# A change to a kernel

A Trainium2 kernel in Tile. Each change is traced through the code before it is run; then its result is given, and at the end why.

## The inputs

From the reference program:

~~~python
kernel_name = 'mk_flamingo_gated_d2_seqx_r4_3807a4'
~~~

The reference program's inputs, by name, type and shape:

~~~text
x: float32 [16, 256, 256]
ctx_1024: float32 [16, 256, 256]
g_xattn: float32 [2]
g_ffn: float32 [2]
L0_xattn_Wq: float32 [256, 256]
L0_xattn_bq: float32 [256]
L0_xattn_Wk: float32 [256, 256]
L0_xattn_bk: float32 [256]
L0_xattn_Wv: float32 [256, 256]
L0_xattn_bv: float32 [256]
L0_xattn_Wo: float32 [256, 256]
L0_xattn_bo: float32 [256]
L0_ffn_gate_w: float32 [8, 256]
L0_ffn_w1: float32 [8, 256, 896]
L0_ffn_w2: float32 [8, 896, 256]
L0_ffn_w3: float32 [8, 256, 896]
L1_xattn_Wq: float32 [256, 256]
L1_xattn_bq: float32 [256]
L1_xattn_Wk: float32 [256, 256]
L1_xattn_bk: float32 [256]
L1_xattn_Wv: float32 [256, 256]
L1_xattn_bv: float32 [256]
L1_xattn_Wo: float32 [256, 256]
L1_xattn_bo: float32 [256]
L1_ffn_router_weight: float32 [16, 256]
L1_ffn_e_bias: float32 [16]
L1_ffn_gate_w: float32 [16, 128, 256]
L1_ffn_up_w: float32 [16, 128, 256]
L1_ffn_down_w: float32 [16, 256, 128]
L1_ffn_sh_gate_w: float32 [256, 256]
L1_ffn_sh_up_w: float32 [256, 256]
L1_ffn_sh_down_w: float32 [256, 256]
~~~

## The kernel

This version passes the check below. Parts that the changes do not touch are left out, as marked.

~~~python
import math
from contextlib import ExitStack
import concourse.bass as bass
import concourse.tile as tile
from concourse import mybir
from concourse.masks import make_identity
from concourse._compat import with_exitstack
F32 = mybir.dt.float32
F16 = mybir.dt.float16
BF16 = mybir.dt.bfloat16
I32 = mybir.dt.int32
U32 = mybir.dt.uint32
AF = mybir.ActivationFunctionType
ALU = mybir.AluOpType
AX = mybir.AxisListType
PSUM = bass.MemoryType.PSUM
DRAM = bass.MemoryType.DRAM
P = 128
B, S, D = 16, 256, 256
NH, DH = 16, 16
NT = B * S // P
E0, F0, CAP = 8, 896, 80
FC = F0 // P
CR = 256
# ... lines 25 to 28 left out
PG = 256
GB = (8, 8)
NPA = tuple(4 * g + 16 for g in GB)
NPG = sum(NPA)
SEGE = (1, 3, 5, 7, 9, 11, 13, 14, 15)
WS = 64.0
EPS = 1e-5
TCK = dict(schedule_with_timeline_sim=True)
HP = 300
PB = (2, 1, 2, 2, 1)
EX, EX2 = 3, 2
WA, WB, WE = 0.5, 1.0, 0.5
SEG = 2
NB = 3
NV = 3
NX = 7
M0 = 9
MQ = 33
SH0 = 27
SHQ = 2
PL = (1, 1)
LA = 3
NX16 = 4
PX = 4
F1 = (4, 4, 5, 5, 6, 6, 7, 7, 8, 12, 13, 13, 14, 14, 15, 15, 16, 16, 17, 18)
PGQ = 12
W0 = 19
class Net:
    def __init__(self, ctx, tc, t):
        self.ctx, self.tc, self.nc, self.t = ctx, tc, tc.nc, t
        nc = self.nc
        self.cp = ctx.enter_context(tc.tile_pool(name="cp", bufs=1))
        self.dp = ctx.enter_context(tc.tile_pool(name="dp", bufs=1, space=DRAM))
        cp = self.cp
        self.ident = cp.tile([P, P], F32, tag="ident", name="ident")
        make_identity(nc, self.ident)
        self.identh = cp.tile([P, P], F16, tag="identh", name="identh")
        nc.vector.tensor_copy(self.identh, self.ident)
        self.negh = cp.tile([P, 8], F32, tag="negh", name="negh")
        nc.vector.memset(self.negh, -0.5)
        graw = cp.tile([P, 4], F32, tag="graw", name="graw")
        nc.sync.dma_start(graw, t["g"])
        self.tg = cp.tile([P, 4], F32, tag="tg", name="tg")
        nc.scalar.activation(self.tg, graw, AF.Tanh)
        self.tgw = cp.tile([P, 4], F32, tag="tgw", name="tgw")
        nc.vector.tensor_scalar(self.tgw, self.tg, 1.0 / WS, None, ALU.mult)
        self.x1q, self.scq = [], []
        self.X, self.crs, self.env, self.st, self.cnt = {}, {}, {}, {}, {}
        self.sx = None
    def tl(self, tag, shape, dt, name, bufs=1, sxb=1):
        n = self.cnt[tag] = self.cnt.get(tag, -1) + 1
        if self.sx is not None and n % 2:
            return self.sx.tile(shape, dt, tag=tag, name=name, bufs=sxb)
        return (self.pp if tag == "PT" else self.sp).tile(shape, dt, tag=tag, name=name, bufs=bufs)
    def dma(self, out, in_):
        return self.nc.sync.dma_start(out, in_)
    def rowsof(self, ap, b):
        return ap[b * S : b * S + S].rearrange("(t p) d -> p t d", p=P)
    def load_x(self, b, src):
        x = self.xp.tile([P, 2, D], F32, tag="X", name=f"X_{b}_{src.name if hasattr(src, 'name') else id(src)}")
        self.dma(x, src if len(src.shape) == 3 else self.rowsof(src, b))
        self.X[b] = x
    def fill(self, dst, r0, r1, c=1280):
        for r in range(r0, r1, c):
            n = min(c, r1 - r) // P
            self.dma(dst[r : r + n * P].rearrange("(c p) d -> p c d", p=P), self.zf.unsqueeze(1).broadcast_to([P, n, 2 * D]))
    def setup_moe(self):
        nc, cp, t = self.nc, self.cp, self.t
        self.tri = cp.tile([P, 2, P], BF16, tag="tri", name="tri")
        nc.vector.memset(self.tri, 1.0)
        nc.gpsimd.affine_select(self.tri[:, 0, :], self.tri[:, 0, :], pattern=[[1, P]], compare_op=ALU.is_ge, fill=0.0, base=0, channel_multiplier=-1)
        self.io8 = cp.tile([P, E0], F32, tag="io8", name="io8")
        nc.gpsimd.iota(self.io8, pattern=[[1, E0]], base=0, channel_multiplier=0, allow_small_or_imprecise_dtypes=True)
        g0 = cp.tile([P, 2, E0], F32, tag="g0", name="g0")
        nc.sync.dma_start(g0, t["gateT"].rearrange("(c p) e -> p c e", p=P))
        self.gT0 = cp.tile([P, 2, 2, E0], F16, tag="gT0", name="gT0")
        nc.scalar.activation(self.gT0[:, 0], g0, AF.Copy, scale=WS)
        nc.vector.scalar_tensor_tensor(self.gT0[:, 1], g0, WS, self.gT0[:, 0], ALU.mult, ALU.subtract)
        self.zb = cp.tile([P, B, 2, 2], F32, tag="zb", name="zb")
        nc.gpsimd.iota(self.zb.rearrange("p b i k -> p (b i k)"), pattern=[[P, 4 * B]], base=0, channel_multiplier=1, allow_small_or_imprecise_dtypes=True)
        self.rows = cp.tile([P, B, 2, 2], I32, tag="rows", name="rows")
        self.rowg = cp.tile([P, B, 2, 2], I32, tag="rowg", name="rowg")
        self.cw = cp.tile([P, B, 2, 2], F32, tag="cw", name="cw")
        self.XS0 = self.dp.tile([T0 + E0 * B * CAP, 2 * D], F16, tag="XS0", name="XS0")
        self.YD = self.dp.tile([P + E0 * B * CAP, D], F32, tag="YD", name="YD")
        self.WD = [[self.dp.tile([P, 6, D], F16, tag=f"WD{e}_{f}", name=f"WD{e}_{f}") for f in range(FC)] for e in range(E0)]
        self.dma(self.YD[:P], self.zf.bitcast(F32))
    def setup_moe1(self):
        nc, cp, t = self.nc, self.cp, self.t
        V = nc.vector
        rr = cp.tile([P, 2, E1], F32, tag="rr", name="rr")
        nc.sync.dma_start(rr, t["rwT"].rearrange("(c p) e -> p c e", p=P))
        self.rT = cp.tile([P, 2, 2, E1], F16, tag="rT", name="rT")
        nc.scalar.activation(self.rT[:, 0], rr, AF.Copy, scale=WS)
        V.scalar_tensor_tensor(self.rT[:, 1], rr, WS, self.rT[:, 0], ALU.mult, ALU.subtract)
        self.eb = cp.tile([P, E1], F32, tag="eb", name="eb")
        nc.sync.dma_start(self.eb, t["ebias"])
        self.io16 = cp.tile([P, E1], F32, tag="io16", name="io16")
        nc.gpsimd.iota(self.io16, pattern=[[1, E1]], base=0, channel_multiplier=0, allow_small_or_imprecise_dtypes=True)
        self.pidx = cp.tile([P, 1], F32, tag="pidx", name="pidx")
        nc.gpsimd.iota(self.pidx, pattern=[[1, 1]], base=0, channel_multiplier=1, allow_small_or_imprecise_dtypes=True)
        self.gtie = cp.tile([P, 2, NG, NG], F32, tag="gtie", name="gtie")
        V.memset(self.gtie, 1.0)
        nc.gpsimd.affine_select(self.gtie[:, 0], self.gtie[:, 0], pattern=[[1, NG], [-1, NG]], compare_op=ALU.is_ge, fill=0.0, base=-1, channel_multiplier=0)
        nc.gpsimd.affine_select(self.gtie[:, 1], self.gtie[:, 1], pattern=[[-1, NG], [1, NG]], compare_op=ALU.is_ge, fill=0.0, base=-1, channel_multiplier=0)
        self.cw1 = cp.tile([P, NT, K1], F32, tag="cw1", name="cw1")
        self.rows1 = cp.tile([P, NT, K1], I32, tag="rows1", name="rows1")
        self.pst = cp.tile([P, 4, E1], F32, tag="pst", name="pst")
        V.memset(self.pst, 0.0)
        self.XN1 = self.dp.tile([NT * P, 2 * D], F16, tag="XN1", name="XN1")
        self.XS1 = self.dp.tile([NPG * PG, 2 * D], F16, tag="XS1", name="XS1")
        self.Y1 = self.dp.tile([NPG * PG, D], F32, tag="Y1", name="Y1")
        self.WD1 = self.dp.tile([E1, P, 3, 2, D], F16, tag="WD1", name="WD1")
        self.pid, self.todo = {}, []
    def setup_dram(self):
        dp = self.dp
        self.DR1 = [dp.tile([2, 3, D, S], F16, tag=f"DR1_{b}", name=f"DR1_{b}") for b in range(B)]
        self.VD1, self.X1D, self.X2D, self.X3D = ([dp.tile([P, 2, D], F32, tag=f"{n}_{b}", name=f"{n}_{b}") for b in range(B)] for n in ("VD1", "X1D", "X2D", "X3D"))
        self.zf = self.cp.tile([P, 2 * D], F16, tag="zf", name="zf")
        self.nc.vector.memset(self.zf, 0.0)
    def ln(self, x, nm, n=2):
        nc, sp = self.nc, self.sp
        st = sp.tile([P, n, 6], F32, tag="lnst", name=f"lnst_{nm}")
        mv = sp.tile([P, n, 2], F32, tag="lnmv", name=f"lnmv_{nm}")
        for i in range(n):
            nc.vector.bn_stats(st[:, i, :], x[:, i, :])
            nc.vector.bn_aggr(mv[:, i, :], st[:, i, :])
        ve = sp.tile([P, n], F32, tag="lnve", name=f"lnve_{nm}")
        nc.vector.tensor_scalar(ve, mv[:, :, 1], EPS, None, ALU.add)
        rs = sp.tile([P, n], F32, tag="lnrs", name=f"lnrs_{nm}")
        nc.gpsimd.tensor_tensor(rs, ve, self.negh[:, :n], ALU.pow)
        xn = sp.tile([P, n, D], F32, tag="lnxn", name=f"lnxn_{nm}")
        for i in range(n):
            nc.vector.tensor_scalar(xn[:, i, :], x[:, i, :], mv[:, i, 0:1], rs[:, i : i + 1], ALU.subtract, ALU.mult)
        return xn
    def split16(self, src, tag, nm, bufs=1):
        nc = self.nc
        s16 = self.tl(tag, [P, 2, 2, D], F16, f"{tag}_{nm}", bufs)
        nc.scalar.activation(s16[:, :, 0, :], src, AF.Copy)
        nc.gpsimd.tensor_tensor(s16[:, :, 1, :], src, s16[:, :, 0, :], ALU.subtract)
        return s16
    def to_t(self, s16, tag, nm, bufs=1):
        dst = self.tl(tag, [P, 4, S], F16, f"{tag}_{nm}", bufs)
        for i in range(2):
            self.nc.sync.dma_start_transpose(dst[:, :, i * P : i * P + P], s16[:, i].rearrange("p h d -> p (h d)"))
        return dst
    def logits(self, pl, xT, w):
        for i in range(2):
            k = 0
            for cc in range(2):
                for a, x in ((0, 0), (1, 0), (0, 1)):
                    self.nc.tensor.matmul(pl[:, i, :], xT[:, 2 * a + cc, i * P : i * P + P], w[:, x, cc, :], start=k == 0, stop=k == 5)
                    k += 1
    def route0(self, b):
        nc, sp, psp = self.nc, self.sp, self.psM
        V = nc.vector
        nm = f"r0_{b}"
        x16 = self.split16(self.ln(self.X.pop(b), nm), "x16", nm, NX16)
        yield
        xT = self.to_t(x16, "xT", nm)
        yield
        pl = psp.tile([P, 2, E0], F32, tag="psm", name=f"pl_{nm}")
        self.logits(pl, xT, self.gT0)
        mx = sp.tile([P, 2], F32, tag="rmx", name=f"mx_{nm}")
        V.tensor_reduce(mx, pl, AX.X, ALU.max)
        pe = sp.tile([P, 2, E0], F32, tag="rpe", name=f"pe_{nm}")
        V.tensor_tensor(pe, pl, mx.unsqueeze(2).broadcast_to([P, 2, E0]), ALU.subtract)
        nc.scalar.activation(pe, pe, AF.Exp, scale=1.0 / WS)
        sm = sp.tile([P, 2], F32, tag="rsm", name=f"sm_{nm}")
# ... lines 198 to 200 left out
        v8 = sp.tile([P, 2, 8], F32, tag="rv8", name=f"v8_{nm}")
        i8 = sp.tile([P, 2, 8], U32, tag="ri8", name=f"i8_{nm}")
# ... lines 203 to 205 left out
        ix = sp.tile([P, 2, 2], F32, tag="rix", name=f"ix_{nm}")
        V.tensor_copy(ix, i8[:, :, :2])
        mk = sp.tile([P, 2, 2, E0], F32, tag="rmk", name=f"mk_{nm}")
        for i in range(2):
            V.tensor_tensor(mk[:, i], self.io8.unsqueeze(1).broadcast_to([P, 2, E0]), ix[:, i, :].unsqueeze(2).broadcast_to([P, 2, E0]), ALU.is_equal)
        mb = sp.tile([P, 2, E0], BF16, tag="rmb", name=f"mb_{nm}")
        V.tensor_tensor(mb, mk[:, :, 0, :], mk[:, :, 1, :], ALU.add)
        yield
        pc = psp.tile([P, 2, E0], F32, tag="psm", name=f"pc_{nm}")
# ... lines 215 to 217 left out
        cnt = sp.tile([P, 2, E0], F32, tag="rcn", name=f"cnt_{nm}")
        V.tensor_copy(cnt, pc)
        kp = sp.tile([P, 2, E0], F32, tag="rkp", name=f"kp_{nm}")
        V.scalar_tensor_tensor(kp, cnt, float(CAP), mb, ALU.is_le, ALU.mult)
        V.tensor_tensor(kp, kp, cnt, ALU.mult)
        pk = sp.tile([P, 2, 2], F32, tag="rpk", name=f"pk_{nm}")
# ... lines 224 to 226 left out
        kk = sp.tile([P, 2, 2], F32, tag="rkk", name=f"kk_{nm}")
# ... lines 228 to 232 left out
        if thr < CAP:
            V.tensor_scalar(pk, pk, float(thr), float((E0 - 1) * CR), ALU.is_gt, ALU.mult)
            V.tensor_tensor(ix, ix, pk, ALU.add)
        V.scalar_tensor_tensor(ix, ix, float(T0 + b * CAP + c0 * (E0 - 1) * CR - 1), self.zb[:, b], ALU.add, ALU.subtract)
        V.tensor_tensor(ix, ix, kk, ALU.mult)
        V.tensor_tensor(ix, ix, self.zb[:, b], ALU.add)
# ... lines 239 to 241 left out
        for i in range(2):
            for k in range(2):
                self.scq.append((self.XS0, self.rows[:, b, i, k : k + 1], x16[:, i], "scatter0"))
    def drain(self, n):
        for i in range(n):
            if self.scq:
                self.scatter(*self.scq.pop(0))
            yield
    def scatter(self, dst, idx, src, group):
        inst = self.nc.gpsimd.indirect_dma_start(out=dst, out_offset=bass.IndirectOffsetOnAxis(ap=idx, axis=0), in_=src.rearrange("p h d -> p (h d)"), in_offset=None)
        self.tc.declare_no_dep(inst.ins, group=group, reason="scatters write distinct rows")
        self.tc.add_to_no_dep_group(group, inst.ins)
        self.tc.declare_no_dep(inst.ins, group=group.replace("scatter", "load"), reason="blocks are loaded once all of their rows are written")
    def combine0(self, b):
        nc = self.nc
        self.load_x(b, self.X1D[b])
        x = self.X[b]
        n = P + E0 * CR * (((b + 1) * CAP - 1) // CR + 1)
        yield
        for i in range(2):
            for k in range(2):
                g = self.sp.tile([P, D], F32, tag="cg", name=f"cg_{b}_{i}_{k}", bufs=3)
                nc.gpsimd.indirect_dma_start(out=g, out_offset=None, in_=self.YD[:n], in_offset=bass.IndirectOffsetOnAxis(ap=self.rowg[:, b, i, k : k + 1], axis=0))
                nc.vector.scalar_tensor_tensor(x[:, i], g, self.cw[:, b, i, k : k + 1], x[:, i], ALU.mult, ALU.add)
                yield
    def glu(self, pu, hT, sl, silu=False):
        nc = self.nc
        if silu:
            nc.scalar.activation(sl, pu[:, 0], AF.Silu, scale=1.0 / WS)
            nc.vector.scalar_tensor_tensor(sl, pu[:, 1], 1.0 / WS, sl, ALU.mult, ALU.mult)
        else:
            nc.scalar.activation(sl, pu[:, 0], AF.Tanh, scale=0.5 / WS)
            nc.vector.scalar_tensor_tensor(sl, sl, 1.0, pu[:, 0], ALU.add, ALU.mult)
            nc.vector.scalar_tensor_tensor(sl, sl, 0.5 / WS / WS, pu[:, 1], ALU.mult, ALU.mult)
        nc.scalar.activation(hT[:, 0], sl, AF.Copy)
        nc.gpsimd.tensor_tensor(hT[:, 1], sl, hT[:, 0], ALU.subtract)
    def moe0(self):
        nc, tc, t = self.nc, self.tc, self.t
        V = nc.vector
        with ExitStack() as c:
            sp = c.enter_context(tc.tile_pool(name="m0", bufs=2, side="right", reuse_waits="tile"))
            seq = [(ch, e, f) for ch in range(NC0) for e in range(E0) for f in range(FC)]
            raws, w13, w2, xg = {}, {}, {}, {}
            def load_raw(n):
                if n < E0 * FC:
                    ch, e, f = seq[n]
                    r = sp.tile([P, 3, D], F32, tag="raw", name=f"raw_{n}")
                    for i, k in enumerate(("w1", "w3")):
                        self.dma(r[:, i].rearrange("p (c j) -> p c j", j=P), t[k][e, :, f * P : f * P + P].rearrange("(c p) j -> p c j", p=P))
                    self.dma(r[:, 2], t["w2"][e, f * P : f * P + P, :])
                    raws[n] = r
            def load_w(n):
# ... lines 294 to 296 left out
                a = w13[n] = sp.tile([P, 2, 2, D], F16, tag="w13", name=f"w13_{n}", bufs=LA + 2)
                b = w2[n] = sp.tile([P, 2, D], F16, tag="w2", name=f"w2_{n}", bufs=FC + LA + 2)
# ... lines 299 to 304 left out
                nc.scalar.activation(a[:, 0], r[:, :2], AF.Copy, scale=WS)
                V.scalar_tensor_tensor(a[:, 1], r[:, :2], WS, a[:, 0], ALU.mult, ALU.subtract)
                nc.scalar.activation(b[:, 0], r[:, 2], AF.Copy, scale=WS)
                V.scalar_tensor_tensor(b[:, 1], r[:, 2], WS, b[:, 0], ALU.mult, ALU.subtract)
                self.dma(wd[:, :4], a.rearrange("p a n d -> p (a n) d"))
                self.dma(wd[:, 4:], b)
            def load_x(n):
                if n < len(seq) and seq[n][2] == 0:
                    ch, e, f = seq[n]
                    x = xg[ch, e] = sp.tile([P, 4, CR], F16, tag="xg", name=f"xg_{ch}_{e}")
                    r0 = T0 + (ch * E0 + e) * CR
                    i = nc.sync.dma_start_transpose(x, self.XS0[r0 : r0 + CR])
                    tc.add_to_no_dep_group("load0", i.ins)
            def up(n, hT):
                ch, e, f = seq[n]
                w, x = w13.pop(n), xg[ch, e]
                pu = self.psU.tile([P, 2, CR], F32, tag="pu", name=f"pu0_{n}")
                for i in range(2):
                    k = 0
                    for cc in range(2):
                        for a, h in ((0, 0), (0, 1), (1, 0)):
                            nc.tensor.matmul(pu[:, i], w[:, a, i, cc * P : cc * P + P], x[:, 2 * h + cc], start=k == 0, stop=k == 5)
                            k += 1
                sl = sp.tile([P, CR], F32, tag="sl", name=f"sl0_{n}")
                self.glu(pu, hT[:, :, f], sl)
            def down(n0, hT):
                ch, e, f = seq[n0]
                py = self.psY.tile([P, 2, D], F32, tag="pu", name=f"py0_{n0}")
                m = 0
                for j in range(2):
                    k = 0
                    for f in range(FC):
                        for a, h in ((0, 0), (0, 1), (1, 0)):
                            nc.tensor.matmul(py[:, j], hT[:, a, f, j * P : j * P + P], w2[n0 + f][:, h, :], start=k == 0, stop=k == 3 * FC - 1)
                            k += 1
                            m += 1
                            if m % 6 == 0 and m < 6 * FC:
                                yield
                for f in range(FC):
                    w2.pop(n0 + f)
                ys = sp.tile([P, 2, D], F32, tag="ys", name=f"ys0_{n0}")
                nc.scalar.activation(ys, py, AF.Copy, scale=1.0 / WS)
                r0 = P + (ch * E0 + e) * CR
                self.dma(self.YD[r0 : r0 + CR].rearrange("(c p) d -> p c d", p=P), ys)
                yield
# ... lines 350 to 356 left out
            for n in range(len(seq) + FC):
                load_raw(n + LA + 2)
                load_w(n + LA)
                if n % FC == 0:
                    load_x(n + FC)
                    hp = hT if n else None
                    if n < len(seq):
                        hT = sp.tile([P, 2, FC, CR], F16, tag="hT", name=f"hT0_{n}")
                    dn = down(n - FC, hp) if n else None
                if n < len(seq):
                    up(n, hT)
                yield
                if dn:
                    next(dn)
                yield
    def route1(self, b):
        nc, sp = self.nc, self.sp
        nm = f"r1_{b}"
        x = self.X.pop(b)
        self.dma(self.X2D[b], x)
        x16 = self.split16(self.ln(x, nm), "x16", nm, NX16)
        self.dma(self.XN1[b * S : b * S + S].rearrange("(t p) d -> p t d", p=P), x16.rearrange("p t h d -> p t (h d)"))
        yield
        xT = self.to_t(x16, "xT", nm)
        yield
        pl = self.psM.tile([P, 2, E1], F32, tag="psm", name=f"pl_{nm}")
        self.logits(pl, xT, self.rT)
        if not self.x1q:
            self.sc1 = sp.tile([P, 2 * SEG, E1], F32, tag="gsc", name=f"sc_{nm}")
        nc.scalar.activation(self.sc1[:, 2 * len(self.x1q) : 2 * len(self.x1q) + 2], pl, AF.Exp, scale=-1.0 / WS)
        self.x1q.append(x16)
        yield
        if b in SEGE:
            q, self.x1q = self.x1q, []
            yield from self.place1(sp, self.psM, 2 * (b + 1) - 2 * len(q), q)
    def place1(self, sp, psp, t0, q):
        nc = self.nc
        V = nc.vector
        n = 2 * len(q)
        nm = f"g1_{t0}"
        def tl(shape, tag, dt=F32):
            return sp.tile(shape, dt, tag=f"g{tag}", name=f"{tag}_{nm}", bufs=1)
        sc = self.sc1[:, :n]
        V.tensor_scalar(sc, sc, 1.0, None, ALU.add)
        V.reciprocal(sc, sc)
        sb = tl([P, n, E1], "sb")
        V.tensor_tensor(sb, sc, self.eb.unsqueeze(1).broadcast_to([P, n, E1]), ALU.add)
        s4 = sb.rearrange("p t (g c) -> p t g c", c=4)
        a = tl([P, 6, n, NG], "a")
        s2 = sb.rearrange("p t (g h c) -> p (t g) h c", h=2, c=2)
        ap = a.rearrange("p k t g -> p k (t g)")
        for h in range(2):
            V.tensor_tensor(ap[:, 2 * h], s2[:, :, h, 0], s2[:, :, h, 1], ALU.max)
            V.tensor_tensor(ap[:, 2 * h + 1], s2[:, :, h, 0], s2[:, :, h, 1], ALU.min)
        V.tensor_tensor(ap[:, 4], ap[:, 0], ap[:, 2], ALU.max)
        V.tensor_tensor(ap[:, 5], ap[:, 0], ap[:, 2], ALU.min)
        V.tensor_tensor(ap[:, 1], ap[:, 1], ap[:, 3], ALU.max)
        V.tensor_tensor(ap[:, 5], ap[:, 5], ap[:, 1], ALU.max)
        V.tensor_tensor(ap[:, 4], ap[:, 4], ap[:, 5], ALU.add)
        gs = a[:, 4]
        yield
        c = tl([P, 2, n, NG * NG], "c")
        gj = gs.unsqueeze(2).broadcast_to([P, n, NG, NG])
        gi = gs.unsqueeze(3).broadcast_to([P, n, NG, NG])
# ... lines 421 to 425 left out
        V.tensor_scalar(a[:, 1], a[:, 0], 2.0, None, ALU.is_lt)
        ms = tl([P, n, E1], "ms")
        V.tensor_tensor(ms.rearrange("p t (g c) -> p t g c", c=4), s4, a[:, 1].unsqueeze(3).broadcast_to([P, n, NG, 4]), ALU.mult)
        V.tensor_scalar(ms, ms, 0.0, None, ALU.add)
        yield
        v8 = tl([P, n, 8], "v8")
        i8 = tl([P, n, 8], "i8", U32)
        for i in range(n):
            V.max(v8[:, i], ms[:, i])
            V.max_index(i8[:, i], v8[:, i], ms[:, i])
        ix = tl([P, n, K1], "ix")
        V.tensor_copy(ix, i8[:, :, :K1])
        em = tl([P, n, K1, E1], "em")
# ... lines 439 to 445 left out
        pc = psp.tile([P, n + 1, E1], F32, tag="psm", name=f"pc_{nm}")
# ... lines 447 to 465 left out
        need, npn, lo, hi, base, d, u, z = (st[:, i] for i in range(8))
# ... lines 467 to 499 left out
    def make_proj(self, L, idx, tp, after=None):
        nc, t, wp, sp = self.nc, self.t, self.wp, self.sp
        whl = wp.tile([P, 2, len(idx), 2, D], F16, tag=f"whl{L}", name=f"whl{L}")
        raws = {}
        for i in idx:
            raws[i] = tp.tile([P, 2, D], F32, tag=f"wraw{L}{i}", name=f"wraw{L}_{i}")
# ... lines 506 to 508 left out
        bqkv = wp.tile([P, 3, 2], F32, tag=f"bqkv{L}", name=f"bqkv{L}")
# ... lines 510 to 514 left out
        bo = tp.tile([1, D], F32, tag=f"bo{L}", name=f"bo{L}")
        self.dma(bo, t[f"bo{L}"])
        bob = wp.tile([64, D + P], F16, tag=f"bob{L}", name=f"bob{L}")
# ... lines 518 to 520 left out
        pb = self.psM.tile([P, 512], F32, tag="psm", name=f"pb{L}")
# ... lines 522 to 528 left out
    def proj(self, L, ps, wi, xh, xl):
        w = self.env[L][0][wi]
        for oc in range(2):
            n = 0
            for kc in range(2):
                for a, x in ((0, xh), (0, xl), (1, xh)):
                    self.nc.tensor.matmul(ps[:, oc, :], w[:, a, kc, oc * P : oc * P + P], x[:, kc, :], start=n == 0, stop=n == 5)
                    n += 1
            yield
    def split_qk(self, L, ps, wi, dr, nm):
        nc, sp = self.nc, self.sp
        bqkv = self.env[L][1]
        qb = sp.tile([P, 2, S], F32, tag="qb", name=f"qb_{nm}")
# ... lines 542 to 549 left out
        h = sp.tile([P, 2, 2, S], F16, tag="st2", name=f"st2_{nm}")
# ... lines 551 to 555 left out
    def load_ctx(self, b):
        if b < B and b not in self.crs:
            self.crs[b] = self.xp.tile([P, 2, S], F32, tag="cr", name=f"cr_{b}", bufs=2)
            self.dma(self.crs[b], self.t["ctxT"].rearrange("(c p) s -> p c s", p=P)[:, :, b * S : b * S + S])
    def ctx_split(self, b):
        nc = self.nc
        self.load_ctx(b)
        self.load_ctx(b + 1)
        cr = self.crs.pop(b)
        ch = self.sp.tile([P, 2, S], F16, tag="ch", name=f"ch_{b}")
        cl = self.sp.tile([P, 2, S], F16, tag="cl", name=f"cl_{b}")
        nc.scalar.activation(ch, cr, AF.Copy)
        nc.gpsimd.tensor_tensor(cl, cr, ch, ALU.subtract)
        return ch, cl
    def kv(self, L, b, c, dr, VZ):
# ... lines 571 to 573 left out
        pk = self.psM.tile([P, 2, S], F32, tag="psm", name=f"pk{L}_{b}")
        yield from self.proj(L, pk, 1, ch, cl)
        self.split_qk(L, pk, 1, dr, f"k{L}_{b}")
        pv = self.psM.tile([P, 2, S], F32, tag="psm", name=f"pv{L}_{b}")
# ... lines 578 to 591 left out
    def kv1(self, b):
        yield from self.kv(1, b, self.cst.pop(b), self.DR1[b], None)
    def attn_setup(self):
        nc, tc, t = self.nc, self.tc, self.t
        self.setup_dram()
        self.wp = wp = self.ctx2.enter_context(tc.tile_pool(name="wp", bufs=1))
        self.xp = self.ctx2.enter_context(tc.tile_pool(name="xp", bufs=NX))
        self.sp = self.ctx2.enter_context(tc.tile_pool(name="sp", bufs=2))
        self.pp = self.qx.enter_context(tc.tile_pool(name="pp", bufs=4))
        self.dq = self.ctx2.enter_context(tc.tile_pool(name="dq", bufs=3, space=DRAM))
        self.psT = self.px.enter_context(tc.tile_pool(name="psT", bufs=PB[0], space=PSUM))
        self.psA = self.px.enter_context(tc.tile_pool(name="psA", bufs=PB[1], space=PSUM))
        self.psM = self.px.enter_context(tc.tile_pool(name="psM", bufs=PB[2], space=PSUM))
        with tc.tile_pool(name="tp", bufs=1, side="right", reuse_waits="tile") as tp:
            self.load_x(0, t["x"])
            self.make_proj(0, (1, 0, 2, 3), tp, lambda i: self.load_ctx(0))
            self.rope = wp.tile([P, 3, S], F32, tag="rope", name="rope")
# ... lines 609 to 614 left out
            self.mk = mk = wp.tile([P, 2, P], F32, tag="mk", name="mk")
# ... lines 616 to 619 left out
            self.nmk = nmk = wp.tile([P, 3, P], F32, tag="nmk", name="nmk")
# ... lines 621 to 624 left out
            for i in range(NV):
                vz = self.pp.tile([P, 2, NH, 32], F32, bufs=1, tag=f"vz{i}", name=f"vz_{i}")
# ... lines 627 to 631 left out
            one = tp.tile([2, 8, S], F16, tag="one", name="one")
            nc.gpsimd.memset(one, 1.0)
            for i in range(NB):
                qk = self.pp.tile([113, 2, 8, S], F16, bufs=1, tag=f"qk{i}", name=f"qk_{i}")
# ... lines 636 to 638 left out
    def stage_a(self, L, b, fill):
        nc, sp = self.nc, self.sp
        it = L * B + b
        QK, VZ = self.QKb[it % NB], self.VZb[it % NV]
        dr = self.DR1[b] if L else self.dq.tile([2, 3, D, S], F16, tag="dr", name=f"dr_{b}")
# ... lines 644 to 652 left out
        xT = self.to_t(self.split16(self.ln(self.X[b], f"a{L}_{b}"), "a16", f"{L}_{b}"), "aT", f"{L}_{b}")
# ... lines 654 to 658 left out
        pq = self.psM.tile([P, 2, S], F32, tag="psm", name=f"pq{L}_{b}")
# ... lines 660 to 666 left out
    def stage_b(self, L, b):
        nc, tc, sp = self.nc, self.tc, self.sp
        QK, VZ = self.st[L * B + b]
        def score(hp, hf, qc, n):
            return QK[64 * hf : 64 * hf + 48, 0, hp, qc * P : qc * P + P], QK[64 * hf : 64 * hf + 48, 1, hp, :n]
        for gr in range(2):
            nm = sp.tile([P, 2, 2, 4], F32, tag="nm", name=f"nm{L}_{b}_{gr}")
            for qc in range(2):
                n = P if L == 1 and qc == 0 else S
                nh = 2 * S // n
                for h2 in range(4 // nh):
                    ss = [self.psE.tile([P, nh, n], F32, tag="pss", name=f"s{L}_{b}_{gr}_{qc}_{h2}_{hf}") for hf in range(2)]
# ... lines 679 to 682 left out
                    for hf in range(2):
# ... lines 684 to 686 left out
                        jk = sp.tile([P, S], BF16, tag="jk", name=f"jk{L}_{b}_{gr}_{qc}_{h2}_{hf}")
# ... lines 688 to 694 left out
            m16 = sp.tile([P, 2, 8], F16, tag="m16", name=f"m16{L}_{b}_{gr}")
            nc.vector.tensor_scalar(m16, nm.rearrange("p c f h -> p c (f h)"), -1.0 if L else 1.0, None, ALU.mult)
            pm = self.psM.tile([8, 2, P], F16, tag="psm", name=f"pm{L}_{b}_{gr}")
            for qc in range(2):
                nc.tensor.transpose(pm[:, qc, :], m16[:, qc], self.identh)
            mt = sp.tile([8, S], F16, tag="mt", name=f"mt{L}_{b}_{gr}")
# ... lines 701 to 705 left out
    def stage_c(self, L, b):
        nc, sp = self.nc, self.sp
        QK, VZ = self.st[L * B + b]
        def score(g, j, kc, q0):
            r0 = 64 * (j // 2)
            return QK[r0 : r0 + 49, 1, 2 * g + j % 2, kc * P : kc * P + P], QK[r0 : r0 + 49, 0, 2 * g + j % 2, q0:]
        OT = [None, None]
        PTs = {}
        av = [None]
        def avm(g):
            if g % 2 == 0:
                av[0] = self.psA.tile([P, 2, S], F32, tag="psa", name=f"av{L}_{b}_{g}")
            a = av[0]
            for kc in range(2):
                q0 = P if L == 1 and kc == 1 else 0
                for j in range(4):
                    nc.tensor.matmul(a[32 * j : 32 * j + 32, g % 2, q0:], VZ[:, kc, 8 * (j // 2) + 2 * g + j % 2, :], PTs[g, kc][:, j, q0:], start=kc == 0, stop=kc == 1)
                yield
            if g % 2 == 1:
                o = OT[g // 2] = self.tl("OT", [P, 2, S], F32, f"OT{L}_{b}_{g}", 3)
                nc.scalar.activation(o, a, AF.Copy)
        for g in range(4):
            for kc in range(2):
                PT = PTs[g, kc] = self.tl("PT", [P, 4, S], F32, f"PT{L}_{b}_{g}_{kc}", 4, PX)
                q0 = kc * P if L else 0
                nh = 2
                ss = [self.psT.tile([P, nh, S - q0], F32, tag="pss", name=f"t{L}_{b}_{g}_{kc}_{i}") for i in range(4 // nh)]
# ... lines 733 to 738 left out
                if L == 0:
                    blk = PT[:, :, kc * P : kc * P + P]
                    nc.gpsimd.tensor_tensor(blk, blk, self.mk[:, kc : kc + 1, :].broadcast_to([P, 4, P]), ALU.mult)
                    continue
                for qc in range(kc, 2):
                    blk = PT[:, :, qc * P : qc * P + P]
                    sg = 1 if qc == kc else -1
                    nc.gpsimd.affine_select(blk, blk, pattern=[[0, 4], [sg, P]], compare_op=ALU.is_ge, fill=0.0, base=0, channel_multiplier=-sg)
            if g > 0:
                yield from avm(g - 1)
        yield from avm(3)
        self.st[L * B + b] = OT
    def stage_e(self, L, b, post):
        nc, sp = self.nc, self.sp
        OT = self.st.pop(L * B + b)
        w, bqkv, bob = self.env[L]
        O = self.tl("O", [P, 2, D], F32, f"O{L}_{b}")
        for i in range(2):
            po = self.psM.tile([P, 4, P], F32, tag="psm", name=f"pn{L}_{b}_{i}")
# ... lines 758 to 760 left out
            rec = sp.tile([P, NH, 1], F32, tag="rec", name=f"rec{L}_{b}_{i}")
# ... lines 762 to 767 left out
        po = self.psM.tile([P, 2, S], F32, tag="psm", name=f"po{L}_{b}")
        x = self.X[b]
        for i in range(2):
            n = 0
            for cc in range(2):
                for a, h in ((0, 0), (0, 1), (1, 0)):
                    nc.tensor.matmul(po[:, i, :], oT[:, 2 * h + cc, i * P : i * P + P], w[3][:, a, cc, :], start=n == 0, stop=False)
                    n += 1
            nc.tensor.matmul(po[:, i, :], bob[:, D:], bob[:, :D], start=False, stop=True)
            nc.vector.scalar_tensor_tensor(x[:, i], po[:, i, :], self.tgw[:, 2 * L : 2 * L + 1], x[:, i], ALU.mult, ALU.add)
            yield
        if not post:
            self.dma(self.rowsof(self.t["out"], b), x)
            self.X.pop(b)
        elif L == 0:
            self.dma(self.X1D[b], x)
    def shared(self, b):
        nc, sp = self.nc, self.sp
        xT = self.tl("xT", [P, 4, S], F16, f"shx_{b}")
        nc.sync.dma_start_transpose(xT, self.XN1[b * S : b * S + S])
        self.load_x(b + B, self.X2D[b])
        x = self.X.pop(b + B)
        yield
        hs = []
        for h in range(2):
            pu = self.psU.tile([P, 2, S], F32, tag="pu", name=f"shu_{b}_{h}")
            for n in range(2):
                k = 0
                for cc in range(2):
                    for a, v in ((0, 0), (0, 1), (1, 0)):
                        nc.tensor.matmul(pu[:, n], self.SH[:, h, n, a, cc * P : cc * P + P], xT[:, 2 * v + cc], start=k == 0, stop=k == 5)
                        k += 1
            hT = sp.tile([P, 2, S], F16, tag=("ch", "cl")[h], name=f"shh_{b}_{h}")
            sl = self.tl("qs2", [P, 2, S], F32, f"shs_{b}_{h}")
            self.glu(pu, hT, sl[:, 0])
            hs.append(hT)
            yield
        py = self.psY.tile([P, 2, D], F32, tag="pu", name=f"shy_{b}")
        for j in range(2):
            k = 0
            for h in range(2):
                for a, v in ((0, 0), (0, 1), (1, 0)):
                    nc.tensor.matmul(py[:, j], hs[h][:, a, j * P : j * P + P], self.SH[:, h, 2, v, :], start=k == 0, stop=k == 5)
                    k += 1
        nc.vector.scalar_tensor_tensor(x, py, self.tgw[:, 3:4], x, ALU.mult, ALU.add)
        self.dma(self.X3D[b], x)
        yield
    def m1_setup(self):
        nc = self.nc
        sh = self.wp.tile([P, 2, 4, 2, D], F16, tag="whl0", name="SH")
        self.SH = sh.rearrange("p a b c d -> p (a b c d)")[:, : 12 * D].rearrange("p (e n a d) -> p e n a d", e=2, n=3, a=2)
        for e in range(E1, -1, -2):
            for n in range(3):
                raw = self.xp.tile([P, 2, D], F32, tag="cr", name=f"raw1_{e}_{n}", bufs=2)
                self.dma(raw, self.t["wm1"][:, e : e + 2, n])
                w = self.SH[:, :, n] if e == E1 else self.sp.tile([P, 2, 2, D], F16, tag="st2", name=f"w1s_{e}_{n}")
                nc.scalar.activation(w[:, :, 0], raw, AF.Copy, scale=WS)
                nc.vector.scalar_tensor_tensor(w[:, :, 1], raw, WS, w[:, :, 0], ALU.mult, ALU.subtract)
                if e < E1:
                    self.dma(self.WD1.rearrange("e p n a d -> p e n a d")[:, e : e + 2, n], w)
                yield
    def close_group(self, i):
        nc, V = self.nc, self.nc.vector
        V.memset(self.pst[:, 0], 0.0)
        V.memset(self.pst[:, 2], float(sum(NPA[: i + 1])))
        pe = self.sp.tile([P, E1 + 1], F32, tag="gpe", name=f"gpe_{i}", bufs=1)
        V.tensor_tensor(pe[:, :E1], self.pst[:, 3], self.io16, ALU.mult)
        V.tensor_reduce(pe[:, E1:], pe[:, :E1], AX.X, ALU.add)
        pp = self.psM.tile([1, P], F32, tag="psm", name=f"gpp_{i}")
        nc.tensor.transpose(pp, pe[:, E1:], self.ident)
        self.pid[i] = self.cp.tile([1, P], I32, tag=f"pid{i}", name=f"pid_{i}")
        V.tensor_copy(self.pid[i], pp)
    def pages(self, g, psU, psY, W1=None):
        nc, sp = self.nc, self.mp
        V = nc.vector
# ... lines 843 to 846 left out
        for b in SEGE:
            if b0 <= b < b0 + GB[g]:
                nt = (b + 1 - b0) * S * K1
                segs.append((2 * a, 2 * b + 2, min(np_, (nt + E1 * (PG - 1)) // PG)))
                a = b + 1
        segs[-1] = (*segs[-1][:2], np_)
        xts, wbs = {}, {}
        def load(k):
            if k >= np_ or k % 2:
                return
            xT = xts[k // 2] = sp.tile([P, 4, 2 * PG], F16, tag="xT1", name=f"m1x_{p0 + k}", bufs=3)
            i = nc.sync.dma_start_transpose(xT, self.XS1[(p0 + k) * PG : (p0 + k + 2) * PG])
            self.tc.add_to_no_dep_group("load1", i.ins)
        def loadw(k):
            if k >= np_:
                return
            ww = sp.tile([P, 6 * D + 2], F16, tag="wb", name=f"m1wb_{p0 + k}", bufs=5)
            w = ww[:, : 6 * D]
            wbs[k] = w.rearrange("p (n a d) -> p n a d", n=3, a=2)
            if W1 is None:
                v = nc.sync.value_load(self.pid[g][:, p0 + k : p0 + k + 1], min_val=0, max_val=E1 - 1)
                self.dma(w, self.WD1.rearrange("e p n a d -> e p (n a d)")[bass.ds(v, 1)].rearrange("o p n -> p (o n)"))
            else:
                ids = ww[0:1, 6 * D :].bitcast(I32)
                V.tensor_copy(ids, self.pid[g][:, p0 + k : p0 + k + 1])
                v = V.value_load(ids, min_val=0, max_val=E1 - 1)
                V.tensor_copy(w, W1[:, bass.ds(v, 1), :].rearrange("p a n -> p (a n)"))
        def up(k):
            xT, wb = xts[k // 2], wbs[k]
            pu = psU.tile([P, 2, PG], F32, tag="pu", name=f"m1pu_{p0 + k}")
            h = k % 2 * PG
            for n in range(2):
                i = 0
                for cc in range(2):
                    for a, x in ((0, 0), (0, 1), (1, 0)):
                        nc.tensor.matmul(pu[:, n], wb[:, n, a, cc * P : cc * P + P], xT[:, 2 * x + cc, h : h + PG], start=i == 0, stop=i == 5)
                        i += 1
            sl = sp.tile([P, PG], F32, tag="sl1", name=f"m1sl_{p0 + k}", bufs=2)
            hT = sp.tile([P, 2, PG], F16, tag="hT1", name=f"m1hT_{p0 + k}", bufs=3)
            self.glu(pu, hT, sl, W1 is not None)
            return hT
        def down(k, hT):
            wb = wbs.pop(k)
            py = psY.tile([P, 2, D], F32, tag="pu", name=f"m1py_{p0 + k}")
            for j in range(2):
                for i, (a, x) in enumerate(((0, 0), (0, 1), (1, 0))):
                    nc.tensor.matmul(py[:, j], hT[:, a, j * P : j * P + P], wb[:, 2, x, :], start=i == 0, stop=i == 2)
            ys = sp.tile([P, 2, D], F32, tag="ys1", name=f"m1ys_{p0 + k}", bufs=2)
            nc.scalar.activation(ys, py, AF.Copy, scale=1.0 / WS)
            r0 = (p0 + k) * PG
            self.dma(self.Y1[r0 : r0 + PG].rearrange("(c p) d -> p c d", p=P), ys)
# ... lines 898 to 901 left out
        for k in range(np_ + 1):
            load(k + 4)
            loadw(k + 4)
            if k < np_:
                hT = up(k)
            yield
            if k:
                down(k - 1, prev)
                while segs and segs[0][2] <= k:
                    a, b, bd = segs.pop(0)
                    self.todo += [(tt, p0 + bd) for tt in range(a, b)]
                if self.todo and k % 2:
                    self.comb(*self.todo.pop(0))
            prev = hT
            yield
    def comb(self, tt, bound):
        nc, sp = self.nc, self.mp
        b = tt // 2
        if tt % 2 == 0:
            self.load_x(b + 2 * B, self.X3D[b])
        xt = self.X[b + 2 * B][:, tt % 2, :]
        for k in range(K1):
            g = sp.tile([P, D], F32, tag="g1", name=f"m1g_{tt}_{k}", bufs=4)
            nc.gpsimd.indirect_dma_start(out=g, out_offset=None, in_=self.Y1[: bound * PG], in_offset=bass.IndirectOffsetOnAxis(ap=self.rows1[:, tt, k : k + 1], axis=0))
            nc.vector.scalar_tensor_tensor(xt, g, self.cw1[:, tt, k : k + 1], xt, ALU.mult, ALU.add)
        if tt % 2:
            self.dma(self.rowsof(self.t["out"], b), self.X.pop(b + 2 * B))
def chain(*gs):
    for g in gs:
        yield from g
def take(g, n):
    for _ in range(n):
        try:
            next(g)
        except StopIteration:
            return
        yield
def merge(gens):
    live = [[g[0], 0, g[1], *(g[2:] or (0.0, 1.0))] for g in gens]
    while live:
        e = min(live, key=lambda v: v[3] + (v[4] - v[3]) * (v[1] + 1) / v[2])
        try:
            next(e[0])
            e[1] += 1
        except StopIteration:
            live.remove(e)
@with_exitstack
def net_kernel(ctx, tc, t, phases=(0, 1, 2, 3)):
    net = Net(ctx, tc, t)
    top = max(phases)
    with ExitStack() as net.ctx2, ExitStack() as net.qx, ExitStack() as net.px, ExitStack() as right:
        net.attn_setup()
        early = ExitStack()
        net.psE = early.enter_context(tc.tile_pool(name="psE", bufs=EX, space=PSUM))
        net.px.callback(early.close)
        net.sx = early.enter_context(tc.tile_pool(name="sxE", bufs=1, side="right", reuse_waits="tile"))
        moe = m1 = pg = None
        sh = []
        shn = 0
        nit = B if top < 2 else 2 * B
        for it in range(nit + 4 + PL[1]):
            if it == M0 and top > 0:
                early.close()
                net.psE, net.sx = net.psT, None
                net.psU = early.enter_context(tc.tile_pool(name="psU", bufs=PB[3], space=PSUM))
                net.psY = early.enter_context(tc.tile_pool(name="psY", bufs=PB[4], space=PSUM))
                moe = net.moe0()
            gens = []
            if it < nit:
                L, b = divmod(it, B)
                fl = []
                if top > 0 and it < 4:
                    n0 = E0 * CAP * B // 4
                    fl.append((net.XS0, T0 + it * n0, T0 + (it + 1) * n0))
                if top > 2:
                    for u, v in enumerate(F1):
                        if v == it and u * 1280 < NPG * PG:
                            fl.append((net.XS1, u * 1280, min(NPG * PG, (u + 1) * 1280)))
                gens.append((net.stage_a(L, b, fl), 10 - 6 * L, 0.0, WA))
                if L == 0 and top > 1:
                    gens.append((net.kv1(b), 4, WA, 1.0))
            if 0 <= it - 1 < nit:
                L, b = divmod(it - 1, B)
                gens.append((net.stage_b(L, b), 18 - 4 * L, 0.0, WB))
            if 0 <= it - 2 < nit:
                L, b = divmod(it - 2, B)
                gens.append((net.stage_c(L, b), 24, 0.0, 1.0))
            if 0 <= it - 3 < nit:
                L, b = divmod(it - 3, B)
                post = top > 2 * L
                e = net.stage_e(L, b, post)
                if post and not PL[L]:
                    e = chain(e, (net.route0, net.route1)[L](b))
                gens.append((e, 6 if not post or PL[L] else 12, 0.0, 1.0))
            if 0 <= it - 4 < nit:
                L, b = divmod(it - 4, B)
                if top > 2 * L and PL[L]:
                    gens.append(((net.route0, net.route1)[L](b), 6, 0.0, 1.0))
            if B <= it + 1 < nit:
                gens.append((net.combine0(it + 1 - B), 5, 0.0, 1.0))
            if net.scq:
                n = 8 if it > B + 4 else 4
                gens.append((net.drain(n), n, 0.0, 1.0))
            if moe and it < B + 12:
                gens.append((take(moe, MQ), MQ, 0.0, 1.0))
            if it == SH0 and top > 2:
                for _ in moe:
                    pass
                net.mp = right.enter_context(tc.tile_pool(name="mp", bufs=1, side="right", reuse_waits="tile"))
                sh = m1_shared(net)
            if it == W0 and top > 2:
                m1 = net.m1_setup()
            if m1 and it < W0 + 7:
                gens.append((take(m1, 4), 4, 0.0, 1.0))
            if it == B + GB[0] + 4 and top > 2:
                net.close_group(0)
                gens.append((net.drain(16), 12, 0.0, 1.0))
            if it == 2 * B + 2 and top > 2:
                net.qx.close()
                wq = net.ctx2.enter_context(tc.tile_pool(name="w1p", bufs=1, reuse_waits="tile"))
                W1 = wq.tile([P, E1, 6 * D], F16, tag="W1", name="W1")
                for e in range(0, E1, 4):
                    net.dma(W1[:, e : e + 4], net.WD1[e : e + 4].rearrange("e p n a d -> p e (n a d)"))
            if it == B + GB[0] + 5 and top > 2:
                pg = net.pages(0, net.psU, net.psY)
            if pg:
                gens.append((take(pg, PGQ), PGQ, 0.0, 1.0))
            if it >= SH0 and top > 2:
                k = min(SHQ, it - 2 * B + 13 - PL[1] - shn)
                shn += k
                gens.append((take(sh, 4 * k), 4 * k + 1, 0.0, 1.0))
            merge(gens)
        while net.scq:
            for _ in net.drain(1):
                pass
# ... lines 1037 to 1044 left out
        if top > 2:
            net.close_group(1)
            net.px.close()
            psU = right.enter_context(tc.tile_pool(name="psU3", bufs=4, space=PSUM, reuse_waits="tile"))
            psY = right.enter_context(tc.tile_pool(name="psY3", bufs=4, space=PSUM, reuse_waits="tile"))
            for _ in net.pages(1, psU, psY, W1):
                pass
            while net.todo:
                net.comb(*net.todo.pop(0))
def m1_shared(net):
    for b in range(B):
        yield from net.shared(b)
def layout(inputs):
    import numpy as np
    f = {k: np.asarray(v) for k, v in inputs.items()}
    a = {}
    a["x"] = f["x"].reshape(B * S, D)
    a["ctxT"] = f["ctx_1024"].reshape(B * S, D).T
    g = np.stack([f["g_xattn"][0], f["g_ffn"][0], f["g_xattn"][1], f["g_ffn"][1]])
    a["g"] = np.broadcast_to(g[None], (P, 4))
    for L in range(2):
        ws = [f[f"L{L}_xattn_W{n}"] for n in "qkvo"]
        ws = [w.T for w in ws] if L else ws
        bs = [f[f"L{L}_xattn_b{n}"] for n in "qkv"]
        byd = np.arange(D).reshape(NH, DH).T.reshape(-1)
        byg = np.arange(D).reshape(2, 4, 2, DH).transpose(1, 0, 2, 3).reshape(-1)
        a[f"wa{L}"] = np.stack([ws[0][:, byd], ws[1][:, byd], ws[2], ws[3][byg]])
        a[f"b{L}"] = np.stack([bs[0][byd], bs[1][byd], bs[2][byg]])
        a[f"bo{L}"] = f[f"L{L}_xattn_bo"][None]
    a["gateT"] = f["L0_ffn_gate_w"].T
    for n in ("w1", "w2", "w3"):
        a[n] = f[f"L0_ffn_{n}"]
    a["rwT"] = f["L1_ffn_router_weight"].T
    a["ebias"] = np.broadcast_to(f["L1_ffn_e_bias"][None], (P, E1))
    def upw(w, ne):
        return w.T.reshape(2, P, ne, P).transpose(1, 2, 0, 3).reshape(P, ne, D)
    g1, u1 = (upw(f[f"L1_ffn_{k}"].reshape(E1 * I1, D), E1) for k in ("gate_w", "up_w"))
    sg, su = (upw(f[f"L1_ffn_{k}"], 2) for k in ("sh_gate_w", "sh_up_w"))
    d1 = f["L1_ffn_down_w"].transpose(2, 0, 1)
    sd = f["L1_ffn_sh_down_w"].T.reshape(2, P, D).transpose(1, 0, 2)
    a["wm1"] = np.concatenate([np.stack([g1, u1, d1], 2), np.stack([sg, su, sd], 2)], 1)
    half = DH // 2
    inv = (1.0 / np.float32(10000.0) ** (np.arange(half, dtype=np.float32) / np.float32(half))).astype(np.float32)
    ang = np.arange(S, dtype=np.float32)[None, :] * inv[:, None]
    cs, sn = np.cos(ang).astype(np.float32), np.sin(ang).astype(np.float32)
    a["rope"] = np.stack([np.repeat(v, NH, axis=0) for v in (cs, -sn, sn)])
    return {k: np.ascontiguousarray(v) for k, v in a.items()}
def build(arrays, phases=(0, 1, 2, 3)):
    import concourse.bacc as bacc
    nc = bacc.Bacc("TRN2", target_bir_lowering=False, num_devices=1)
    t = {n: nc.dram_tensor(f"in_{n}", a.shape, mybir.dt.from_np(a.dtype), kind="ExternalInput").ap() for n, a in arrays.items()}
    t["out"] = nc.dram_tensor("out_0", (B * S, D), F32, kind="ExternalOutput").ap()
    with tile.TileContext(nc, **TCK) as tc:
        net_kernel(tc, t, phases)
    return nc
def kernel(**inputs):
    from concourse.bass_utils import run_bass_kernel_spmd as run
    arrays = layout(inputs)
    nc = build(arrays)
    r = run(nc, [{f"in_{n}": a for n, a in arrays.items()}], core_ids=[0])
    return r.results[0]["out_0"].reshape(B, S, D)
~~~

## The check

Each version is built for the chip and then run in the instruction-level simulator with its race detector on. The run must end, and the outputs must be finite and agree with the reference within bounds. A version can fail by a data race, a semaphore race, a deadlock, NaN or inf, wrong values, a read of memory that it has not written, or a refusal by the build. The simulator fills memory that was never written with NaN and refuses most reads of bytes that still belong to an earlier tile. Tile gives a tile its slot at its first write; tiles of one tag take their slots in the order in which the code first writes them, while other ready work may be reordered; a deadlock over slots is found when the kernel is built. The race detector takes semaphore waits and drains, with what follows from them, as order. Queue order serves between TensorE's matmuls and transposes, except in the row-tile case below; on another engine it does not order a compute instruction's write after an earlier compute instruction's read, whatever the distance. It also counts as data races, when nothing orders them, two engines on one PSUM bank and 32-partition quadrant, reads included; two matmuls from different row tiles of one tiling mode into one bank and quadrant; and two Pool instructions in which different Q7 cores both read or both write the same 16 partitions, the cores being counted from each operand's start partition. A wait on an engine's compute instruction covers its earlier compute instructions. Most reads of SBUF or PSUM bytes last written under another tensor's name are refused, padding included.

## Change 1, to the kernel above

~~~diff
--- before.py
+++ after.py
@@ -53,6 +53,9 @@
 F1 = (4, 4, 5, 5, 6, 6, 7, 7, 8, 12, 13, 13, 14, 14, 15, 15, 16, 16, 17, 18)
 PGQ = 12
 W0 = 19
+SHD = 8
+LOE = 1
+CBM = 1
 class Net:
     def __init__(self, ctx, tc, t):
         self.ctx, self.tc, self.nc, self.t = ctx, tc, tc.nc, t
@@ -139,7 +142,7 @@
         self.XS1 = self.dp.tile([NPG * PG, 2 * D], F16, tag="XS1", name="XS1")
         self.Y1 = self.dp.tile([NPG * PG, D], F32, tag="Y1", name="Y1")
         self.WD1 = self.dp.tile([E1, P, 3, 2, D], F16, tag="WD1", name="WD1")
-        self.pid, self.todo = {}, []
+        self.pid, self.todo, self.glus = {}, [], 0
     def setup_dram(self):
         dp = self.dp
         self.DR1 = [dp.tile([2, 3, D, S], F16, tag=f"DR1_{b}", name=f"DR1_{b}") for b in range(B)]
@@ -264,7 +267,7 @@
                 nc.gpsimd.indirect_dma_start(out=g, out_offset=None, in_=self.YD[:n], in_offset=bass.IndirectOffsetOnAxis(ap=self.rowg[:, b, i, k : k + 1], axis=0))
                 nc.vector.scalar_tensor_tensor(x[:, i], g, self.cw[:, b, i, k : k + 1], x[:, i], ALU.mult, ALU.add)
                 yield
-    def glu(self, pu, hT, sl, silu=False):
+    def glu(self, pu, hT, sl, silu=False, lo=0):
         nc = self.nc
         if silu:
             nc.scalar.activation(sl, pu[:, 0], AF.Silu, scale=1.0 / WS)
@@ -274,7 +277,9 @@
             nc.vector.scalar_tensor_tensor(sl, sl, 1.0, pu[:, 0], ALU.add, ALU.mult)
             nc.vector.scalar_tensor_tensor(sl, sl, 0.5 / WS / WS, pu[:, 1], ALU.mult, ALU.mult)
         nc.scalar.activation(hT[:, 0], sl, AF.Copy)
-        nc.gpsimd.tensor_tensor(hT[:, 1], sl, hT[:, 0], ALU.subtract)
+        self.glus += 1
+        e = nc.vector if lo and self.glus % lo == 0 else nc.gpsimd
+        e.tensor_tensor(hT[:, 1], sl, hT[:, 0], ALU.subtract)
     def moe0(self):
         nc, tc, t = self.nc, self.tc, self.t
         V = nc.vector
@@ -373,9 +378,10 @@
         nc, sp = self.nc, self.sp
         nm = f"r1_{b}"
         x = self.X.pop(b)
-        self.dma(self.X2D[b], x)
         x16 = self.split16(self.ln(x, nm), "x16", nm, NX16)
-        self.dma(self.XN1[b * S : b * S + S].rearrange("(t p) d -> p t d", p=P), x16.rearrange("p t h d -> p t (h d)"))
+        if b < SHD:
+            self.dma(self.X2D[b], x)
+            self.dma(self.XN1[b * S : b * S + S].rearrange("(t p) d -> p t d", p=P), x16.rearrange("p t h d -> p t (h d)"))
         yield
         xT = self.to_t(x16, "xT", nm)
         yield
@@ -389,6 +395,8 @@
         if b in SEGE:
             q, self.x1q = self.x1q, []
             yield from self.place1(sp, self.psM, 2 * (b + 1) - 2 * len(q), q)
+        if b >= SHD:
+            yield from self.shared_mlp(b, x, xT)
     def place1(self, sp, psp, t0, q):
         nc = self.nc
         V = nc.vector
@@ -782,12 +790,14 @@
         elif L == 0:
             self.dma(self.X1D[b], x)
     def shared(self, b):
-        nc, sp = self.nc, self.sp
-        xT = self.tl("xT", [P, 4, S], F16, f"shx_{b}")
-        nc.sync.dma_start_transpose(xT, self.XN1[b * S : b * S + S])
+        xT = self.mp.tile([P, 4, S], F16, tag="shx", name=f"shx_{b}", bufs=2)
+        self.nc.sync.dma_start_transpose(xT, self.XN1[b * S : b * S + S])
         self.load_x(b + B, self.X2D[b])
         x = self.X.pop(b + B)
         yield
+        yield from self.shared_mlp(b, x, xT)
+    def shared_mlp(self, b, x, xT):
+        nc, sp = self.nc, self.sp
         hs = []
         for h in range(2):
             pu = self.psU.tile([P, 2, S], F32, tag="pu", name=f"shu_{b}_{h}")
@@ -883,7 +893,7 @@
                         i += 1
             sl = sp.tile([P, PG], F32, tag="sl1", name=f"m1sl_{p0 + k}", bufs=2)
             hT = sp.tile([P, 2, PG], F16, tag="hT1", name=f"m1hT_{p0 + k}", bufs=3)
-            self.glu(pu, hT, sl, W1 is not None)
+            self.glu(pu, hT, sl, W1 is not None, LOE)
             return hT
         def down(k, hT):
             wb = wbs.pop(k)
@@ -910,7 +920,7 @@
                 while segs and segs[0][2] <= k:
                     a, b, bd = segs.pop(0)
                     self.todo += [(tt, p0 + bd) for tt in range(a, b)]
-                if self.todo and k % 2:
+                if self.todo and k % CBM == 0:
                     self.comb(*self.todo.pop(0))
             prev = hT
             yield
@@ -996,7 +1006,7 @@
             if 0 <= it - 4 < nit:
                 L, b = divmod(it - 4, B)
                 if top > 2 * L and PL[L]:
-                    gens.append(((net.route0, net.route1)[L](b), 6, 0.0, 1.0))
+                    gens.append(((net.route0, net.route1)[L](b), 6 + 3 * L, 0.0, 1.0))
             if B <= it + 1 < nit:
                 gens.append((net.combine0(it + 1 - B), 5, 0.0, 1.0))
             if net.scq:
@@ -1027,7 +1037,7 @@
             if pg:
                 gens.append((take(pg, PGQ), PGQ, 0.0, 1.0))
             if it >= SH0 and top > 2:
-                k = min(SHQ, it - 2 * B + 13 - PL[1] - shn)
+                k = min(SHQ, SHD - shn, it - 2 * B + 13 - PL[1] - shn)
                 shn += k
                 gens.append((take(sh, 4 * k), 4 * k + 1, 0.0, 1.0))
             merge(gens)
@@ -1052,7 +1062,7 @@
             while net.todo:
                 net.comb(*net.todo.pop(0))
 def m1_shared(net):
-    for b in range(B):
+    for b in range(SHD):
         yield from net.shared(b)
 def layout(inputs):
     import numpy as np
~~~

### Trace

**1. Hunks in order.**
- Constants `SHD = 8`, `LOE = 1`, `CBM = 1`.
- `setup_moe1`: adds the Python counter `self.glus`.
- `glu`: gains `lo`; the low-half subtract can go to VectorE (buffers `hT`, `sl`).
- `route1`: X2D and XN1 are stored only for b < 8, after the layer norm; for b >= 8 it ends in `shared_mlp(b, x, xT)`.
- `shared`: its `xT` moves from tag "xT" in sp to tag "shx" in mp, bufs 2; the body is split off as `shared_mlp` (tags pu, ch, cl, qs2).
- `pages`: passes `LOE`; `comb` runs at every k.
- `net_kernel`: route weight becomes 6 + 3L; the shared count k gains the limit `SHD - shn`.
- `m1_shared`: runs b 0 to 7.

**2. Does `self.glus` exist at the first `glu`?** `moe0` calls it from iteration 9. The call to `setup_moe1` is not printed. That method creates `self.XS1`, and `fl.append((net.XS1, ...))` evaluates it at iteration 4, as `F1[0] = 4`. The counter therefore exists before iteration 9.

**3. VectorE subtract.** `lo=1` makes `self.glus % 1 == 0` true for each page; moe0 and shared keep lo=0 and Pool. Operands are `sl` (F32) and `hT[:, 0]` (F16), both in SBUF from partition 0, output F16 in SBUF. VectorE computes in fp32 internally, per the Trainium skill's VectorE page, so the residual is formed as before. Both inputs start in one quadrant, so that page's hang condition does not arise. The ScalarE write of `hT[:, 0]` comes earlier through a tracked tile, and the page matmuls read afterwards.

**4. Schedule of the shared work.** `route1(b)` runs at iteration b + 20. At 27, k = min(2, 8, 7) = 2. At 28, min(2, 6, 6) = 2; at 29, min(2, 4, 5) = 2; at 30, min(2, 2, 4) = 2; at 31, min(2, 0, 3) = 0. `shared` has four yields (load, two halves, end), so `take(sh, 4 * k)` finishes whole batches. Batches 6 and 7 run at 30; `route1(7)` wrote X2D and XN1 at 27. Batches 0 and 1 at 27 were written at 20 and 21. With k = 0 the weight is 1, so `merge` divides by nothing zero.

**5. Operands of `shared_mlp` inside `route1(8)`, iteration 28.** `SH` comes from `m1_setup`: e = 16 down to 0 by 2 gives 9 trips of 3, 27 yields, and iterations 19 to 25 supply 28 steps. psU and psY open at 9. Is the layout of `xT` the same? `to_t` transposes `s16[:, i]` seen as (h d), giving chunk 2h + cc; `shared` transposes XN1 rows stored as `(h d)`. Both give `xT[:, 2 * v + cc]`. The `x` in hand is the tile that X2D formerly carried, and the layer norm does not write it.

**6. Slots of "xT".** `sx` is None from iteration 9, so `tl` uses sp with bufs 1. The route tile now lives through `place1` to the second half of `shared_mlp`. Would another "xT" be first written meanwhile? `shared` was the interleaved user and now takes "shx"; `route0` ended at iteration 20; the next `route1` is created in the next iteration, after `merge` has exhausted this one. One slot is enough.

**7. Slots of "X", bufs 7.** This is the main deadlock suspicion, since the route tile now lives to the end of its generator. At iteration 30: combine loads batch 15; stages a, b, c, e hold 14, 13, 12, 11; route holds 10; shared holds one. That is 7. The two shared batches run one after the other. Would a `comb` tile be the eighth? With PGQ = 12, `pages` advances six k per iteration from 29. The first segment ends at b = 1; NPA = 4g + 16 suggests K1 = 4, so its bound is (2048 + 16·255) // 256 = 23, reached at iteration 32. Combine requires it + 1 < 32, so it stops at 30, as does shared. At 31, stages a, b, c, e and route hold 5. At 32, stages b, c, e and route hold 4, plus one for comb. Code order alone is therefore a feasible order for seven slots, which closes the cycle through the single psY slot (py waiting on x, x waiting on route).

**8. Other tags now used by two generators.** "ch" and "cl" belong to sp with bufs 2: one from shared and one from route at 28 to 30 makes two. The context splits belong to layer 0, over by iteration 15. "qs2" (bufs 1) is allocated and consumed within one step. `pu` and `py` are also written and read between yields. Each is [P, 2, 256] F32, one 2 KiB bank; the second half's start clears bits after the first half's group is finished. `py` is the only PSUM input of the VectorE add.

**9. Space of "shx".** 4·256·2 B = 2 KiB, two slots, 4096 B. Printed mp tags: xT1 12288, wb about 15520, sl1 2048, hT1 3072, ys1 4096, g1 4096: about 41120, now about 45216. The earlier right-side m0 pool held raw 6144, w13 10240, w2 12288, xg 4096, sl 2048, ys 4096, hT 14336 = 53248, and is exhausted before mp opens. On the left, W1 is 49152 B against pp's 16 + 12 + 24 KiB = 53248. The new peak stays below the old one on printed tags; part of `pages` is left out.

**10. After `qx.close()` at 34.** `route1(15)` runs at 35, within the range to 36. Its `shared_mlp` uses sp, psU, psY and `SH` in wp; only PT, vz and qk lived in pp. psU closes with px after the loop.

**11. `comb` at every k.** Todo entries appear when `segs[0][2] <= k`, after `down(k - 1)`, so pages below the bound are emitted. X3D for 0 to 7 is emitted by iteration 30, before 32. X3D for 8 to 15 is written by `route1` through 35; group 1 combines after the loop. The g1 slots are used gather by gather, and Y1 and X3D dependencies are tracked.

**12. Scatters, declared free of dependencies against "load1".** Batches 6 and 7 queue 16 entries at 27. At 28 the drains offer 8 + 16 pops, while `route1(8)` is not in SEGE and adds none, so the queue is empty before `pages` starts at 29. The changed route weight does not alter this. x16 stays within four: a pair drains 8 per iteration over two iterations while two newer tiles exist. The ordering lines in `pages` and `place1` are partly left out and untouched.

**13. Weighing.** No fault was found. The riskiest new access is the late in-place write of `x` in `route1`, which extends an X slot; it is closed by `SHD - shn` stopping shared at 30, before comb begins at 32. The remaining risk is a hidden tag in mp or a hidden X user. The forecast is a pass.

Verdict before the run: it passes the check (chance of passing: 88 in 100).

### Result

The version passed the check.

## Why change 1 passed

A near version deadlocked:

~~~text
DeadlockException: Deadlock detected!
Tile cg_15_1_1_23766 (needed by I-23769, InstDMACopy from kernel.py::267) is waiting for a slot of tag 'cg' of pool 'sp' (bufs=3); all of that tag's slots are held by cg_15_0_0_23308, cg_15_0_1_23527, cg_15_1_0_23666.
Tile shx_5_22553 (needed by I-22554, InstDmaTransposeAnt from kernel.py::794) is waiting for a slot of tag 'xT' of pool 'sp' (bufs=1); all of that tag's slots are held by xT_r1_9_22230.
Tile m1wb_9_22842 (needed by I-22852, InstDMACopy from kernel.py::87) is waiting for a slot of tag 'wb' of pool 'mp' (bufs=5); all of that tag's slots are held by m1wb_4_22102, m1wb_5_22261, m1wb_6_22408, m1wb_7_22567, m1wb_8_22672.
[cut]
~~~

From that version to this one:

~~~diff
--- before.py
+++ after.py
@@ -791,5 +791,5 @@
             self.dma(self.X1D[b], x)
     def shared(self, b):
-        xT = self.tl("xT", [P, 4, S], F16, f"shx_{b}")
+        xT = self.mp.tile([P, 4, S], F16, tag="shx", name=f"shx_{b}", bufs=2)
         self.nc.sync.dma_start_transpose(xT, self.XN1[b * S : b * S + S])
         self.load_x(b + B, self.X2D[b])
~~~

The change makes `route1(b)` keep its "xT" tile for b >= 8 through `place1` and both halves of `shared_mlp`, while that tag has one slot in `sp`. From iteration 28 to 30, `merge` interleaves it with `shared`. Taking `shared`'s tile from `self.mp` under tag "shx" with `bufs=2` keeps the two apart.

The near version took it through `self.tl("xT", ...)`. Its message names the pair: `shx_5` waits for the only xT slot, held by `xT_r1_9`. Both belong to iteration 29: batches 4 and 5 of `shared`, and `route1(9)`. The return edge is not in the message. Likely it is the tag "pu" of `psU`: `shu_5`'s tiles precede at least one of `shu_9`'s in code order, tiles of a tag are first written in that order, and `shu_5`'s matmuls need `shx_5`. So the last readers of `xT_r1_9` cannot run. The waits for `cg` and `m1wb_9` are likely consequences.

The deciding rule comes from the checker's statement of Tile's slot order, with the holder from the message: a tile held across yields must not share a single slot with another generator's later tile if tiles that need that later tile come first in a tag that the held tile's last reader also takes. In the passing kernel before the change, `route1`'s last read of xT was in `self.logits`, before `place1`. The build refuses the near version, so nothing reaches a chip.

The trace in hindsight. The forecast was right. Step 6 decided it: shared "was the interleaved user and now takes "shx"". Step 7 treated the X slots as the main suspicion and step 13 ranked them riskiest; its count of 7 at iteration 30 holds on recount, but the near run met the xT slot.

One step is false. Step 6: "`route0` ended at iteration 20"; `divmod(it - 4, B)` gives its last batch, 15, at iteration 19, and 20 starts `route1(0)`. The conclusion stands.

Step 12's 16 queued entries and its x16 count rest on left-out lines of `place1`, step 7's K1 = 4 is inferred, and step 9's mp total omits left-out lines of `pages`. The pass settles that the space fits and that no hidden X user deadlocks the build.

To carry over. When a change lengthens a tile's life across yields in one interleaved generator, list the other generators that write the same tag, and check whether the tile's last reader also needs a slot of a tag that the other generator takes first.
